# A change to a kernel

A Trainium2 kernel in raw Bass. Each change is traced through the code before it is run; then its result is given, and at the end why.

## The reference

~~~python
import numpy as np
import jax
import jax.numpy as jnp
def _softmax(x, axis=-1):
    return jax.nn.softmax(x, axis=axis)
def _gelu(x):
    return jax.nn.gelu(x, approximate=True)
def _silu(x):
    return jax.nn.silu(x)
def _sigmoid(x):
    return jax.nn.sigmoid(x)
def _layernorm(x, axis=-1, eps=1e-05):
    m = jnp.mean(x, axis=axis, keepdims=True)
    v = jnp.var(x, axis=axis, keepdims=True)
    return (x - m) / jnp.sqrt(v + eps)
def _scatter_add(tgt, idx, src, axis=0):
    return tgt.at[idx].add(src)
def _segment_sum(src, seg, n):
    return jax.ops.segment_sum(src, seg, n)
kernel_name = 'mk_sandwich_d1_jaxref_r2_b83cda'
def setup_inputs(seed: int=0):
    np.random.seed(seed)
    _w = jnp.asarray
    def _L0_attn_setup():
        import jax, jax.numpy as jnp
        import numpy as np
        B, T, D = (2, 1024, 512)
        H = 16
        DH = D // H
        EPS = 1e-06
        def _feature_map(x):
            return jax.nn.elu(x) + 1.0
        key = jax.random.key(seed)
        ks = jax.random.split(key, 9)
        s = 0.02
        return {'x': jax.random.normal(ks[0], (B, T, D), dtype=jnp.float32), 'Wq': jax.random.normal(ks[1], (D, D), dtype=jnp.float32) * s, 'bq': jnp.zeros((D,), dtype=jnp.float32), 'Wk': jax.random.normal(ks[2], (D, D), dtype=jnp.float32) * s, 'bk': jnp.zeros((D,), dtype=jnp.float32), 'Wv': jax.random.normal(ks[3], (D, D), dtype=jnp.float32) * s, 'bv': jnp.zeros((D,), dtype=jnp.float32), 'Wo': jax.random.normal(ks[4], (D, D), dtype=jnp.float32) * s, 'bo': jnp.zeros((D,), dtype=jnp.float32)}
    _L0_attn_in = _L0_attn_setup()
    def _L0_ffn_setup():
        import jax, jax.numpy as jnp
        import numpy as np
        BLOCK_SIZE = 32
        FP6_E2M3_MAX = 7.5
        def _build_fp6_e2m3_grid():
            vals = set()
            for bits in range(64):
                s = bits >> 5 & 1
                e = bits >> 3 & 3
                m = bits & 7
                v = m / 8.0 if e == 0 else (1.0 + m / 8.0) * 2.0 ** (e - 1)
                vals.add(-v if s else v)
            return np.array(sorted(vals), dtype=np.float32)
        _GRID = jnp.asarray(_build_fp6_e2m3_grid())
        def _nearest_on_grid(x, grid):
            idx = jnp.clip(jnp.searchsorted(grid, x), 0, grid.shape[0] - 1)
            idx_lo = jnp.maximum(idx - 1, 0)
            v_hi = grid[idx]
            v_lo = grid[idx_lo]
            return jnp.where(jnp.abs(x - v_lo) <= jnp.abs(x - v_hi), v_lo, v_hi)
        def _mx_quantize(t, eps=1e-30):
            rows, K = t.shape
            blocks = t.reshape(rows, K // BLOCK_SIZE, BLOCK_SIZE)
            scales = jnp.maximum(jnp.max(jnp.abs(blocks), axis=-1) / FP6_E2M3_MAX, eps)
            q = _nearest_on_grid(blocks / scales[..., None], _GRID)
            return (q, scales)
        key = jax.random.key(seed)
        k1, k2, k3 = jax.random.split(key, 3)
        x = jax.random.normal(k1, (8, 4096, 512), dtype=jnp.float32)
        weight = jax.random.normal(k2, (512, 512), dtype=jnp.float32) * 0.02
        bias = jax.random.normal(k3, (512,), dtype=jnp.float32) * 0.02
        return {'x': x, 'weight': weight, 'bias': bias}
    _L0_ffn_in = _L0_ffn_setup()
    _d = {'L0_attn_x': _L0_attn_in['x'], 'L0_attn_Wq': _L0_attn_in['Wq'], 'L0_attn_bq': _L0_attn_in['bq'], 'L0_attn_Wk': _L0_attn_in['Wk'], 'L0_attn_bk': _L0_attn_in['bk'], 'L0_attn_Wv': _L0_attn_in['Wv'], 'L0_attn_bv': _L0_attn_in['bv'], 'L0_attn_Wo': _L0_attn_in['Wo'], 'L0_attn_bo': _L0_attn_in['bo'], 'L0_ffn_weight': _L0_ffn_in['weight'], 'L0_ffn_bias': _L0_ffn_in['bias']}
    _x0 = _d['L0_attn_x']
    _d['L0_attn_x'] = jax.random.normal(jax.random.fold_in(jax.random.key(seed), 1), (4, 4096, 512), dtype=_x0.dtype)
    del _x0
    return _d
def reference(L0_attn_x, L0_attn_Wq, L0_attn_bq, L0_attn_Wk, L0_attn_bk, L0_attn_Wv, L0_attn_bv, L0_attn_Wo, L0_attn_bo, L0_ffn_weight, L0_ffn_bias):
    def _L0_attn_ref(x, Wq, bq, Wk, bk, Wv, bv, Wo, bo):
        import jax, jax.numpy as jnp
        import numpy as np
        B, T, D = (2, 1024, 512)
        H = 16
        DH = D // H
        EPS = 1e-06
        def _feature_map(x):
            return jax.nn.elu(x) + 1.0
        b, t, d = x.shape
        q = (x @ Wq.T + bq).reshape(b, t, H, DH).transpose(0, 2, 1, 3)
        k = (x @ Wk.T + bk).reshape(b, t, H, DH).transpose(0, 2, 1, 3)
        v = (x @ Wv.T + bv).reshape(b, t, H, DH).transpose(0, 2, 1, 3)
        q = _feature_map(q)
        k = _feature_map(k)
        kv = jnp.einsum('bhtd,bhte->bhtde', k, v)
        kv_cum = jnp.cumsum(kv, axis=2)
        numerator = jnp.einsum('bhtd,bhtde->bhte', q, kv_cum)
        k_cum = jnp.cumsum(k, axis=2)
        denominator = jnp.einsum('bhtd,bhtd->bht', q, k_cum)
        denominator = jnp.maximum(denominator, EPS)[..., None]
        out = numerator / denominator
        out = out.transpose(0, 2, 1, 3).reshape(b, t, d)
        return out @ Wo.T + bo
    def _L0_ffn_ref(x, weight, bias):
        import jax, jax.numpy as jnp
        import numpy as np
        BLOCK_SIZE = 32
        FP6_E2M3_MAX = 7.5
        def _build_fp6_e2m3_grid():
            vals = set()
            for bits in range(64):
                s = bits >> 5 & 1
                e = bits >> 3 & 3
                m = bits & 7
                v = m / 8.0 if e == 0 else (1.0 + m / 8.0) * 2.0 ** (e - 1)
                vals.add(-v if s else v)
            return np.array(sorted(vals), dtype=np.float32)
        _GRID = jnp.asarray(_build_fp6_e2m3_grid())
        def _nearest_on_grid(x, grid):
            idx = jnp.clip(jnp.searchsorted(grid, x), 0, grid.shape[0] - 1)
            idx_lo = jnp.maximum(idx - 1, 0)
            v_hi = grid[idx]
            v_lo = grid[idx_lo]
            return jnp.where(jnp.abs(x - v_lo) <= jnp.abs(x - v_hi), v_lo, v_hi)
        def _mx_quantize(t, eps=1e-30):
            rows, K = t.shape
            blocks = t.reshape(rows, K // BLOCK_SIZE, BLOCK_SIZE)
            scales = jnp.maximum(jnp.max(jnp.abs(blocks), axis=-1) / FP6_E2M3_MAX, eps)
            q = _nearest_on_grid(blocks / scales[..., None], _GRID)
            return (q, scales)
        batch_shape = x.shape[:-1]
        in_features = x.shape[-1]
        x2 = x.astype(jnp.float32).reshape(-1, in_features)
        w2 = weight.astype(jnp.float32)
        xq, xs = _mx_quantize(x2)
        wq, ws = _mx_quantize(w2)
        xd = (xq * xs[..., None]).reshape(x2.shape)
        wd = (wq * ws[..., None]).reshape(w2.shape)
        out = xd @ wd.T + bias
        return out.reshape(*batch_shape, -1)
    x = L0_attn_x
    x = x + _layernorm(_L0_attn_ref(_layernorm(x, axis=-1), L0_attn_Wq, L0_attn_bq, L0_attn_Wk, L0_attn_bk, L0_attn_Wv, L0_attn_bv, L0_attn_Wo, L0_attn_bo), axis=-1)
    x = x + _layernorm(_L0_ffn_ref(_layernorm(x, axis=-1), L0_ffn_weight, L0_ffn_bias), axis=-1)
    return x
_drawn_inputs = setup_inputs
def setup_inputs(seed=0):
    import zlib
    import numpy as np
    out = dict(_drawn_inputs(seed))
    spreads = {'L0_attn_bq': (0.0, 2.0),
     'L0_attn_bk': (0.0, 2.0),
     'L0_attn_bv': (0.0, 0.1),
     'L0_attn_bo': (0.0, 0.1)}
    factors = {'L0_attn_Wq': 22.352, 'L0_attn_Wk': 5.803}
    for name, (base, spread) in spreads.items():
        noise = np.random.default_rng([zlib.crc32(name.encode()), seed]).standard_normal(out[name].shape)
        drawn = base * np.exp(spread * noise) if base else spread * noise
        out[name] = jnp.asarray(drawn.astype(out[name].dtype))
    for name, factor in factors.items():
        out[name] = (out[name] * factor).astype(out[name].dtype)
    return out
~~~

## The kernel

This version passes the check below. Parts that the changes do not touch are left out, as marked.

~~~python
from contextlib import ExitStack
import concourse.bass as bass
from concourse import mybir
F32 = mybir.dt.float32
F32R = mybir.dt.float32r
FP8 = mybir.dt.float8e4
ALU = mybir.AluOpType
ACT = mybir.ActivationFunctionType
AX_X = mybir.AxisListType.X
P = 128
NSEQ, LEN, D = 4, 4096, 512
HEADS, DH = 16, 32
G = D // P
HPG = P // DH
TILES = LEN // P
ROWS = NSEQ * P
BLOCK = 32
NBLK = D // BLOCK
FP6_MAX = 7.5
MX_EPS = 1e-30
DEN_EPS = 1e-6
LN_EPS = 1e-5
FP8_SHIFT = 64.0
WORK0, WORK1, DEN, ATT = range(4)
BANK_ORDER = [
# ... lines 26 to 35 left out
BANK_OF = dict(BANK_ORDER)
STAGES = [stage for stage, _ in BANK_ORDER]
HALVES = 2
HROWS = ROWS // HALVES
SEL_END = (HALVES - 1) * 32 + (G - 1) * HPG
# ... lines 41 to 45 left out
def count(tile, n, per=4):
    return tile * per + n + 1
def build(nc, x, wq, wk, wv, wo, wf, bq, bk, bv, bo, bf, consts, out):
    ctx = ExitStack()
    with ctx:
        def sb(name, shape, dt=F32):
            return ctx.enter_context(nc.sbuf_tensor(name, shape, dt))
        def sem(name):
            return ctx.enter_context(nc.semaphore(name))
        w_hi = {m: sb(f"w{m}_hi", [P, G, D], F32R) for m in "qkvof"}
        w_lo = {m: sb(f"w{m}_lo", [P, G, D], F32R) for m in "qkvof"}
        bias_q = sb("bias_q", [P, G])
        bias_k = sb("bias_k", [P, G])
        minus_bias_q = sb("minus_bias_q", [P, G])
        minus_bias_k = sb("minus_bias_k", [P, G])
        bias_v = sb("bias_v", [P, D])
        bias_o = sb("bias_o", [P, D])
        bias_f = sb("bias_f", [P, D])
        ident = sb("ident", [P, P])
        causal = sb("causal", [P, P])
        den_sel = sb("den_sel", [P, SEL_END + P], F32R)
        bc_sel = sb("bc_sel", [P, G, HALVES, P], F32R)
# ... lines 68 to 72 left out
        exp_t = sb("exp_t", [P, 2, ROWS])
        KT = sb("KT", [P, G, ROWS])
        QT = sb("QT", [P, G, ROWS])
        V = sb("V", [P, NSEQ, D])
        kc = sb("kc", [P, G, ROWS])
        carry = sb("carry", [P, G, NSEQ])
# ... lines 79 to 82 left out
        A = sb("A", [P, HPG, G, P])
        S = sb("S", [P, NSEQ, G, P])
# ... lines 85 to 88 left out
        q8 = sb("q8", [P, NSEQ, D], FP8)
        amax = sb("amax", [P, NSEQ, NBLK])
        xs = sb("xs", [P, NSEQ, NBLK])
        rxs = sb("rxs", [P, NSEQ, NBLK])
        xd = sb("xd", [P, D])
# ... lines 94 to 98 left out
        F_PLACE = [0, 1, 0, 2]
# ... lines 100 to 106 left out
        w_amax = sb("w_amax", [P, G * NBLK])
        work = [ctx.enter_context(nc.psum_tensor(f"work{n}", [P, D], F32)) for n in range(2)]
        den_bank = ctx.enter_context(nc.psum_tensor("den_bank", [P, ROWS], F32))
        att_bank_flat = ctx.enter_context(nc.psum_tensor("att_bank", [P, D], F32))
        att_bank = att_bank_flat[:].rearrange("p (g t) -> p g t", g=G)
        score_bank = [ctx.enter_context(nc.psum_tensor(f"score{j}", [P, G, P], F32)) for j in range(HPG)]
        loaded = sem("loaded")
        x_in_loaded = [sem(f"x_in_loaded{n}") for n in range(2)]
        x_res_loaded = [sem(f"x_res_loaded{n}") for n in range(NSEQ)]
        f_place_free = [sem(f"f_place_free{n}") for n in range(3)]
        half_set = sem("half_set")
        w8_set = sem("w8_set")
        passed = sem("passed")
        set_act = sem("set_act")
        set_dve = sem("set_dve")
        set_pe = sem("set_pe")
        x_tr = sem("x_tr")
        k_mm = sem("k_mm")
        q_mm = sem("q_mm")
# ... lines 126 to 154 left out
        v_set = sem("v_set")
# ... lines 156 to 160 left out
        a_set = sem("a_set")
        oT_set = sem("oT_set")
        s_set = sem("s_set")
# ... lines 164 to 177 left out
        r_set = sem("r_set")
        xd_set = sem("xd_set")
        out_set = sem("out_set")
        STAGE = {"k": KT, "q": QT, "v": V, "o": kc}
        W_DRAM = {"k": wk, "q": wq, "v": wv, "o": wo}
        N_SETUP = 4 + 1 + 2 + 3 + 2 + 2
        freed = {"x": (xT_set, 4), "k": (k_act, 4), "q": (q_act, 4), "v": (v_set, 4), "bc": (qn_set, 4),
                 "kn": (kn_set, 4), "st": (s_set, 4), "o": (o_biased, 4), "xd": (xdT_set, 4),
                 "f": (f_biased, 4), "att": (oT_set, 4), "den": (den_clamped, 1)}
        def wait_apart(engine, semaphore, value):
            engine.wait_ge(semaphore, value)
            engine.sem_inc(passed, 1)
        def bank(stage):
            return [work[0], work[1], den_bank, att_bank_flat][BANK_OF[stage]]
        def had_before(stage, here, before):
            at = STAGES.index(stage)
            for back in range(1, at + len(STAGES) + 1):
                turns, other = (at - back) // len(STAGES), STAGES[(at - back) % len(STAGES)]
                if BANK_OF[other] == BANK_OF[stage] and tile_of(other) in (before if turns else here):
                    return other, turns
            return None
        def product_wait(i, g):
            return (kcq_set[g // 2], count(i, g % 2, 2))
        def low_wait(i, g):
            return (kcq_lo_set[g // 2], count(i, g % 2, 2))
# ... lines 203 to 209 left out
        def _(sp):
            for s in f_place_free:
                sp.sem_inc(s, 16)
            for m in "kqvo":
                sp.dma_start(STAGE[m][:], W_DRAM[m]).then_inc(loaded, 16)
            sp.dma_start(A[:].rearrange("p j g t -> p (j g t)"), wf).then_inc(loaded, 16)
            sp.dma_start(bias_q[:], bq).then_inc(loaded, 16)
            sp.dma_start(bias_k[:], bk).then_inc(loaded, 16)
            for dst, src in ((bias_v, bv), (bias_o, bo), (bias_f, bf)):
                sp.dma_start(dst[:], src.to_broadcast([P, D])).then_inc(loaded, 16)
            sp.dma_start(ident[:], consts[:, 0:P]).then_inc(loaded, 16)
            sp.dma_start(causal[:], consts[:, P:2 * P]).then_inc(loaded, 16)
            sp.dma_start(xd[:, 0:SEL_END + P], consts[:, 2 * P:2 * P + SEL_END + P]).then_inc(loaded, 16)
            sp.dma_start(exp_t[:].rearrange("p u r -> p (u r)"),
                         consts[:, 3 * P + SEL_END:3 * P + SEL_END + HALVES * D]).then_inc(loaded, 16)
            def load_x(tile, b):
                slot = b % 2
                if b >= 2:
                    sp.wait_ge(xn_set, count(tile, b - 2))
                elif not (isinstance(tile, int) and tile == 0):
                    sp.wait_ge(xn_set, count(tile - 1, b + 2))
                sp.dma_start(x_in[:, slot, :], x[b, bass.ts(tile, P), :]).then_inc(x_in_loaded[slot], 16)
            def load_res(tile, b):
                if not (isinstance(tile, int) and tile == 0):
                    sp.wait_ge(out_set, count(tile - 1, b))
                sp.dma_start(x_res[:, b, :], x[b, bass.ts(tile, P), :]).then_inc(x_res_loaded[b], 16)
            def store(tile, b):
                sp.wait_ge(out_set, count(tile, b))
                sp.dma_start(out[b, bass.ts(tile, P), :], f_out[b]).then_inc(f_place_free[F_PLACE[b]], 16)
            def turn(i, prev, cur, nxt):
                if nxt:
                    load_x(i + 1, 0)
                    load_x(i + 1, 1)
                for b in range(NSEQ):
                    if prev:
                        store(i - 1, b)
                    if cur:
                        load_res(i, b)
                    if nxt and b >= 2:
                        load_x(i + 1, b)
            for b in range(NSEQ):
                load_x(0, b)
            turn(0, False, True, True)
            with sp.Fori(1, TILES - 1) as i:
                turn(i, True, True, True)
            turn(TILES - 1, True, True, False)
            turn(TILES, True, False, False)
            for place, s in enumerate(f_place_free):
                sp.wait_ge(s, 16 * (1 + F_PLACE.count(place) * TILES))
        @block.tensor
        def _(pe):
            pe.wait_ge(set_dve, 4)
            for g in range(G):
                if g >= 2:
                    pe.wait_ge(set_dve, 4 + g - 1)
                for c in range(G):
                    last = nc.tensor.transpose(work[g % 2][:, c * P:(c + 1) * P],
                                               A[:, c, g, :], ident[:])
                last.then_inc(set_pe, 1)
            pe.wait_ge(set_dve, 9)
            pe.wait_ge(set_act, 1)
            def take(i, stage, here, before):
                found = had_before(stage, here, before)
                if found is None:
                    return
                other, turns = found
                reader, per = freed[other[0]]
                pe.wait_ge(reader, count(i + turns + tile_of(other), other[1], per))
            def product3(dst, st_hi, st_lo, mv_hi, mv_lo, groups=range(G)):
                for c in groups:
                    nc.tensor.matmul(dst, st_hi(c), mv_hi(c), start=(c == 0), stop=False)
# ... lines 281 to 283 left out
            def by_feature(m, g):
                cols = slice(g * P, (g + 1) * P)
                return product3(bank((m, g))[:], lambda c: w_hi[m][:, c, cols], lambda c: w_lo[m][:, c, cols],
                                lambda c: xT_hi[:, c, :], lambda c: xT_lo[:, c, :])
            def by_row(m, b, hi, lo, cols, groups=range(G)):
                return product3(bank((m, b))[:], lambda c: hi[:, c, cols], lambda c: lo[:, c, cols],
                                lambda c: w_hi[m][:, c, :], lambda c: w_lo[m][:, c, :], groups)
            def transposes(stage, src):
                for g in range(G):
                    last = nc.tensor.transpose(bank(stage)[:, g * P:(g + 1) * P], src(g), ident[:])
                return last
            def turn(i, here, before):
                prev, cur, nxt = -1 in here, 0 in here, 1 in here
                def k(g):
                    if cur:
                        take(i, ("k", g), here, before)
                        if g == 0:
                            pe.wait_ge(xT_set, count(i, 3))
                        by_feature("k", g).then_inc(k_mm, 1)
                def q(g):
                    if cur:
                        take(i, ("q", g), here, before)
                        by_feature("q", g).then_inc(q_mm, 1)
                def v(b, c):
                    if cur:
                        if c == 0:
                            take(i, ("v", b), here, before)
                        last = by_row("v", b, xT_hi, xT_lo, slice(b * P, (b + 1) * P), [c])
                        if c == G - 1:
                            last.then_inc(v_mm, 1)
                def den(g):
                    if cur:
                        if g == 0:
                            take(i, ("den", 0), here, before)
                        pe.wait_ge(*low_wait(i, g))
                        for u in range(HALVES):
                            window = SEL_END - 32 * u - HPG * g
                            sel = den_sel[:, window:window + P]
# ... lines 322 to 324 left out
                            last = nc.tensor.matmul(den_bank[:, 0:HROWS], sel, kcq_lo[:, g % 2, half],
                                                    start=False, stop=(g == G - 1 and u == HALVES - 1))
                        last.then_inc(den_mm, 1)
                def bc(g):
                    if cur:
# ... lines 330 to 336 left out
                def scores(b, g):
                    if cur:
# ... lines 339 to 341 left out
                        for j in range(HPG):
# ... lines 343 to 347 left out
                            if g == G - 1:
                                last.then_inc(score_mm, 1)
                def kn(b):
                    if cur:
                        take(i, ("kn", b), here, before)
                        transposes(("kn", b), lambda g: KT[:, g, b * P:(b + 1) * P]).then_inc(kn_tr, 1)
                def attend(b):
                    if cur:
                        pe.wait_ge(a_set, count(i, b * HPG + HPG - 1, 16))
                        pe.wait_ge(v_set, count(i, b))
                        if not isinstance(i, int) or i > 0:
                            pe.wait_ge(s_set, count(i - 1, b))
                        take(i, ("att", b), here, before)
                        for g in range(G):
                            nc.tensor.matmul(att_bank[:, g, :], S[:, b, g, :], QT[:, g, b * P:(b + 1) * P],
                                             start=True, stop=False, skip_group_check=True)
                            for j in range(HPG):
                                feats = slice((g * HPG + j) * DH, (g * HPG + j + 1) * DH)
                                last = nc.tensor.matmul(att_bank[j * DH:(j + 1) * DH, g, :], V[:, b, feats],
                                                        A[:, j, g, :], start=False, stop=True,
                                                        skip_group_check=True)
                        last.then_inc(att_mm, 1)
                def state(b):
                    if cur:
                        take(i, ("st", b), here, before)
                        pe.wait_ge(kn_set, count(i, b))
                        for g in range(G):
                            for j in range(HPG):
                                feats = slice((g * HPG + j) * DH, (g * HPG + j + 1) * DH)
                                last = nc.tensor.matmul(bank(("st", b))[j * DH:(j + 1) * DH, g * DH:(g + 1) * DH],
                                                        Kn[:, feats], V[:, b, feats], start=True, stop=True)
                        last.then_inc(st_mm, 1)
                def x_transposes(b):
                    if nxt:
                        take(i, ("x", b), here, before)
                        pe.wait_ge(xn_set, count(i + 1, b))
                        transposes(("x", b), lambda g: xn[:, g * P:(g + 1) * P]).then_inc(x_tr, 1)
                def o(tile, b):
                    take(i, ("o", b), here, before)
                    pe.wait_ge(oT_set, count(tile, b))
                    by_row("o", b, oT_hi, oT_lo, slice(0, P)).then_inc(o_mm, 1)
                def xd_transposes(b):
                    if prev:
                        take(i, ("xd", b), here, before)
                        pe.wait_ge(xd_set, count(i - 1, b))
                        transposes(("xd", b), lambda g: xd[:, g * P:(g + 1) * P]).then_inc(xd_tr, 1)
                def f(b):
                    if prev:
                        take(i, ("f", b), here, before)
                        pe.wait_ge(xdT_set, count(i - 1, b))
                        by_row("f", b, xdT_hi[b % 2], xdT_lo[b % 2], slice(0, P)).then_inc(f_mm, 1)
                k(0)
# ... lines 400 to 445 left out
                        o(i, b - 1)
                    attend(b)
                    state(b)
            for b in range(NSEQ):
                found = had_before(("x", b), {1}, set())
                if found:
                    pe.wait_ge(xT_set, count(0, found[0][1]))
                pe.wait_ge(xn_set, count(0, b))
                transposes(("x", b), lambda g: xn[:, g * P:(g + 1) * P]).then_inc(x_tr, 1)
            turn(0, {0, 1}, {1})
            with pe.Fori(1, TILES - 1) as i:
                turn(i, {-1, 0, 1}, {-1, 0, 1})
            turn(TILES - 1, {-1, 0}, {-1, 0, 1})
            turn(TILES, {-1}, {-1, 0})
        @block.scalar
        def _(act):
            act.wait_ge(loaded, 16 * N_SETUP)
            for m in "kqvo":
                nc.scalar.copy(w_hi[m][:], STAGE[m][:])
            nc.scalar.copy(den_sel[:], xd[:, 0:SEL_END + P])
            nc.scalar.copy(bc_sel[:].rearrange("p g u c -> p (g u c)"),
                           exp_t[:].rearrange("p u r -> p (u r)")).then_inc(set_act, 1)
            for g in range(G):
                act.wait_ge(set_pe, g + 1)
                nc.scalar.copy(w_hi["f"][:, g, :], work[g % 2][:]).then_inc(set_act, 1)
            def x_hi(tile, b):
                act.wait_ge(x_tr, count(tile, b))
                nc.scalar.copy(xT_hi[:, :, b * P:(b + 1) * P],
                               bank(("x", b))[:].rearrange("p (g t) -> p g t", g=G)).then_inc(xT_hi_set, 1)
            def norm(tile, n, b, dst, src):
                act.wait_ge(rstd_set[n], count(tile, b))
                return nc.scalar.activation(dst, src, ACT.Identity, bias=shift[n][:, b:b + 1],
                                            scale=rs[n][:, b:b + 1])
            def x_norm(tile, b):
                if b > 0:
                    act.wait_ge(x_tr, count(tile, b - 1))
                elif not (isinstance(tile, int) and tile == 0):
                    act.wait_ge(x_tr, count(tile - 1, 3))
                norm(tile, "x", b, xn[:], x_in[:, b % 2, :]).then_inc(xn_set, 1)
            def feature_map(i, m, g, dst, mm, clamped, done, added):
# ... lines 486 to 491 left out
                nc.scalar.activation(dst[:, g, :], bank((m, g))[:], ACT.Relu, bias=bias[:, g:g + 1]).then_inc(done, 1)
                act.wait_ge(clamped, count(i, g))
                nc.scalar.activation(exp_t[:, g % 2, :], exp_t[:, g % 2, :], ACT.Exp,
                                     scale=-1.0).then_inc(exp_done[m], 1)
            def turn(i, prev, cur, nxt):
                def k(g):
                    if cur:
                        if g >= 2:
                            added = (k_set, count(i, g - 2))
                        elif isinstance(i, int) and i == 0:
                            added = None
                        else:
                            added = (q_set, count(i - 1, g + 2))
                        feature_map(i, "k", g, KT, k_mm, k_clamped, k_act, added)
                def q(g):
                    if cur:
                        added = (q_set, count(i, g - 2)) if g >= 2 else (k_set, count(i, g + 2))
                        feature_map(i, "q", g, QT, q_mm, q_clamped, q_act, added)
# ... lines 510 to 580 left out
            for b in range(NSEQ):
                x_norm(0, b)
                x_hi(0, b)
            turn(0, False, True, True)
            with act.Fori(1, TILES - 1) as i:
                turn(i, True, True, True)
            turn(TILES - 1, True, True, False)
            turn(TILES, True, False, False)
        @block.vector
        def _(dve):
            nc.vector.memset(S[:], 0.0)
            nc.vector.memset(carry[:], 0.0)
            dve.wait_ge(loaded, 16 * N_SETUP)
            nc.vector.tensor_scalar(minus_bias_q[:], bias_q[:], -1.0, None, ALU.mult)
            nc.vector.tensor_scalar(minus_bias_k[:], bias_k[:], -1.0, None, ALU.mult)
            wf_blocks = A[:].rearrange("p j g t -> p (j g t)").rearrange("p (n k) -> p n k", k=BLOCK)
            w8 = q8[:].rearrange("p b d -> p (b d)").rearrange("p (n k) -> p n k", k=BLOCK)
            wide = [P, G * NBLK, BLOCK]
            nc.vector.tensor_reduce(w_amax[:], wf_blocks, AX_X, ALU.max, apply_absolute_value=True).then_inc(set_dve, 1)
            dve.wait_ge(set_dve, 1)
            ws = xs[:].rearrange("p b n -> p (b n)")
            rws = rxs[:].rearrange("p b n -> p (b n)")
            nc.vector.tensor_scalar(ws, w_amax[:], FP8_SHIFT / FP6_MAX, FP8_SHIFT * MX_EPS,
                                    ALU.mult, ALU.max).then_inc(set_dve, 1)
            dve.wait_ge(set_dve, 2)
            nc.vector.reciprocal(rws, ws).then_inc(set_dve, 1)
            dve.wait_ge(set_dve, 3)
            nc.vector.tensor_tensor(w8, wf_blocks, rws.unsqueeze(2).to_broadcast(wide), ALU.mult,
                                    saturate=False).then_inc(w8_set, 1)
            dve.wait_ge(w8_set, 1)
            nc.vector.tensor_tensor(wf_blocks, w8, ws.unsqueeze(2).to_broadcast(wide), ALU.mult).then_inc(set_dve, 1)
            for g in range(G):
                dve.wait_ge(set_act, 2 + g)
                nc.vector.tensor_tensor(w_lo["f"][:, g, :], work[g % 2][:], w_hi["f"][:, g, :].bitcast(F32),
                                        ALU.subtract).then_inc(set_dve, 1)
            for m in "kqvo":
                last = nc.vector.tensor_tensor(w_lo[m][:], STAGE[m][:], w_hi[m][:].bitcast(F32), ALU.subtract)
            last.then_inc(set_dve, 1)
            def stats(tile, n, b, src):
                nc.vector.bn_stats(bn[n][:, b, :], src).then_inc(seen[n], 1)
                wait_apart(dve, seen[n], count(tile, b))
                nc.vector.bn_aggr(mv[n][:, b, :], bn[n][:, b, :]).then_inc(joined[n], 1)
                dve.wait_ge(joined[n], count(tile, b))
                nc.vector.tensor_scalar(ve[n][:, b:b + 1], mv[n][:, b, 1:2], LN_EPS, None,
                                        ALU.add).then_inc(var_set[n], 1)
            def x_stats(tile, b):
                dve.wait_ge(x_in_loaded[b % 2], 16 * count(tile, b // 2, 2))
                stats(tile, "x", b, x_in[:, b % 2, :])
            def x_lo(tile, b):
                dve.wait_ge(xT_hi_set, count(tile, b))
                cols = slice(b * P, (b + 1) * P)
                nc.vector.tensor_tensor(xT_lo[:, :, cols], bank(("x", b))[:].rearrange("p (g t) -> p g t", g=G),
                                        xT_hi[:, :, cols].bitcast(F32), ALU.subtract).then_inc(xT_set, 1)
            def turn(i, prev, cur, nxt):
# ... lines 635 to 639 left out
                def scan(g):
                    if cur:
                        dve.wait_ge(k_set, count(i, g))
                        if isinstance(i, int) and i == 0 and g == 0:
                            dve.wait_ge(set_dve, 9)
                        for b in range(NSEQ):
                            cols = slice(b * P, (b + 1) * P)
                            last = nc.vector.tensor_tensor_scan(kc[:, g, cols], KT[:, g, cols], KT[:, g, cols],
                                                                carry[:, g, b:b + 1], ALU.add, ALU.bypass)
                            last.then_inc(scanned, 1)
                        dve.wait_ge(scanned, count(i, g * NSEQ + 3, 16))
                        nc.vector.tensor_copy(carry[:, g, :], kc[:, g, :].rearrange("p (b t) -> p b t", b=NSEQ)
                                              [:, :, P - 1]).then_inc(kc_set, 1)
# ... lines 653 to 710 left out
                def r_stats(tile, b):
                    dve.wait_ge(r_set, count(tile, b))
                    stats(tile, "r", b, x_res[:, b, :])
# ... lines 714 to 731 left out
                        nc.vector.tensor_tensor(xdT_lo[b % 2], bank(("xd", b))[:].rearrange("p (g t) -> p g t", g=G),
                                                xdT_hi[b % 2].bitcast(F32), ALU.subtract).then_inc(xdT_set, 1)
# ... lines 734 to 800 left out
                        x_stats(i + 1, b + 1)
                    if cur and b >= 1:
                        r_stats(i, b - 1)
            for b in range(NSEQ):
                x_stats(0, b)
                x_lo(0, b)
            turn(0, False, True, True)
            with dve.Fori(1, TILES - 1) as i:
                turn(i, True, True, True)
# ... lines 810 to 812 left out
        def _(pool):
            nc.gpsimd.memset(minus_half[:], -0.5).then_inc(half_set, 1)
            pool.wait_ge(half_set, 1)
            def rstd(tile, n, b):
                pool.wait_ge(var_set[n], count(tile, b))
                nc.gpsimd.tensor_tensor(rs[n][:, b:b + 1], ve[n][:, b:b + 1], minus_half[:],
                                        ALU.pow).then_inc(rs_set[n], 1)
                wait_apart(pool, rs_set[n], count(tile, b))
                nc.gpsimd.tensor_scalar(shift[n][:, b:b + 1], mv[n][:, b, 0:1], rs[n][:, b:b + 1], -1.0,
                                        ALU.mult, ALU.mult).then_inc(rstd_set[n], 1)
            def turn(i, prev, cur, nxt):
                def residual(tile, b):
                    pool.wait_ge(x_res_loaded[b], 16 * count(tile, 0, 1))
                    pool.wait_ge(o_normed, count(tile, b))
                    nc.gpsimd.tensor_tensor(x_res[:, b, :], x_res[:, b, :], o_buf[:, b % 2, :],
                                            ALU.add).then_inc(r_set, 1)
# ... lines 829 to 848 left out
                def output(b):
                    if prev:
                        pool.wait_ge(f_normed, count(i - 1, b))
                        nc.gpsimd.tensor_tensor(f_out[b], f_out[b], x_res[:, b, :],
                                                ALU.add).then_inc(out_set, 1)
# ... lines 854 to 876 left out
                output(2)
                if prev:
                    rstd(i - 1, "f", 3)
                output(3)
                for b in range(1, NSEQ):
                    if nxt:
                        rstd(i + 1, "x", b)
                    if cur and b >= 2:
                        rstd(i, "r", b - 2)
                    if cur:
                        rstd(i, "o", b - 1)
                        residual(i, b - 1)
            for b in range(NSEQ):
                rstd(0, "x", b)
            turn(0, False, True, True)
            with pool.Fori(1, TILES - 1) as i:
                turn(i, True, True, True)
            turn(TILES - 1, True, True, False)
            turn(TILES, True, False, False)
def shape_constants(np):
    ident = np.eye(P, dtype=np.float32)
    causal = np.triu(np.ones((P, P), np.float32))
# ... lines 899 to 907 left out
def kernel(L0_attn_x, L0_attn_Wq, L0_attn_bq, L0_attn_Wk, L0_attn_bk, L0_attn_Wv, L0_attn_bv,
# ... lines 909 to 912 left out
    def input_major(w):
        return np.ascontiguousarray(np.asarray(w).T.reshape(G, P, D).transpose(1, 0, 2))
    def row(v):
        return np.asarray(v).reshape(1, D)
    def by_group(v):
        return np.ascontiguousarray(np.asarray(v).reshape(G, P).T)
# ... lines 919 to 928 left out
    args = [nc.dram_tensor(f"in_{n}", a.shape, F32, kind="ExternalInput").ap() for n, a in arrays.items()]
    out = nc.dram_tensor("out", (NSEQ, LEN, D), F32, kind="ExternalOutput").ap()
# ... lines 931 to 934 left out
~~~

## The check

Each version is built for the chip and then run in the instruction-level simulator with its race detector on. The run must end, and the outputs must be finite and agree with the reference within bounds. A version can fail by a data race, a semaphore race, a deadlock, NaN or inf, wrong values, a read of memory that it has not written, or a refusal by the build. The simulator fills memory that was never written with NaN and refuses most reads of bytes that still belong to an earlier tile.

## Change 1, to the kernel above

~~~diff
--- before.py
+++ after.py
@@ -110,16 +110,24 @@
         att_bank_flat = ctx.enter_context(nc.psum_tensor("att_bank", [P, D], F32))
         att_bank = att_bank_flat[:].rearrange("p (g t) -> p g t", g=G)
         score_bank = [ctx.enter_context(nc.psum_tensor(f"score{j}", [P, G, P], F32)) for j in range(HPG)]
-        loaded = sem("loaded")
+        wf_loaded = sem("wf_loaded")
+        w_loaded = {m: sem(f"w_loaded_{m}") for m in "kqvo"}
+        small_loaded = sem("small_loaded")
         x_in_loaded = [sem(f"x_in_loaded{n}") for n in range(2)]
         x_res_loaded = [sem(f"x_res_loaded{n}") for n in range(NSEQ)]
         f_place_free = [sem(f"f_place_free{n}") for n in range(3)]
         half_set = sem("half_set")
         w8_set = sem("w8_set")
         passed = sem("passed")
-        set_act = sem("set_act")
-        set_dve = sem("set_dve")
-        set_pe = sem("set_pe")
+        w_hi_set = sem("w_hi_set")
+        w_lo_set = sem("w_lo_set")
+        wf_quantised = sem("wf_quantised")
+        wf_tr = sem("wf_tr")
+        wf_hi_set = sem("wf_hi_set")
+        wf_lo_set = sem("wf_lo_set")
+        minus_set = sem("minus_set")
+        sel_set = sem("sel_set")
+        state_zeroed = sem("state_zeroed")
         x_tr = sem("x_tr")
         k_mm = sem("k_mm")
         q_mm = sem("q_mm")
@@ -178,9 +186,10 @@
         r_set = sem("r_set")
         xd_set = sem("xd_set")
         out_set = sem("out_set")
+        wf_bank = [den_bank, att_bank_flat]
         STAGE = {"k": KT, "q": QT, "v": V, "o": kc}
         W_DRAM = {"k": wk, "q": wq, "v": wv, "o": wo}
-        N_SETUP = 4 + 1 + 2 + 3 + 2 + 2
+        N_WF, N_SMALL = 2, 8
         freed = {"x": (xT_set, 4), "k": (k_act, 4), "q": (q_act, 4), "v": (v_set, 4), "bc": (qn_set, 4),
                  "kn": (kn_set, 4), "st": (s_set, 4), "o": (o_biased, 4), "xd": (xdT_set, 4),
                  "f": (f_biased, 4), "att": (oT_set, 4), "den": (den_clamped, 1)}
@@ -210,18 +219,6 @@
         def _(sp):
             for s in f_place_free:
                 sp.sem_inc(s, 16)
-            for m in "kqvo":
-                sp.dma_start(STAGE[m][:], W_DRAM[m]).then_inc(loaded, 16)
-            sp.dma_start(A[:].rearrange("p j g t -> p (j g t)"), wf).then_inc(loaded, 16)
-            sp.dma_start(bias_q[:], bq).then_inc(loaded, 16)
-            sp.dma_start(bias_k[:], bk).then_inc(loaded, 16)
-            for dst, src in ((bias_v, bv), (bias_o, bo), (bias_f, bf)):
-                sp.dma_start(dst[:], src.to_broadcast([P, D])).then_inc(loaded, 16)
-            sp.dma_start(ident[:], consts[:, 0:P]).then_inc(loaded, 16)
-            sp.dma_start(causal[:], consts[:, P:2 * P]).then_inc(loaded, 16)
-            sp.dma_start(xd[:, 0:SEL_END + P], consts[:, 2 * P:2 * P + SEL_END + P]).then_inc(loaded, 16)
-            sp.dma_start(exp_t[:].rearrange("p u r -> p (u r)"),
-                         consts[:, 3 * P + SEL_END:3 * P + SEL_END + HALVES * D]).then_inc(loaded, 16)
             def load_x(tile, b):
                 slot = b % 2
                 if b >= 2:
@@ -247,8 +244,26 @@
                         load_res(i, b)
                     if nxt and b >= 2:
                         load_x(i + 1, b)
-            for b in range(NSEQ):
-                load_x(0, b)
+            def load(dst, src, signal):
+                sp.dma_start(dst, src).then_inc(signal, 16)
+            load_x(0, 0)
+            load_x(0, 1)
+            load(ident[:], consts[:, 0:P], wf_loaded)
+            load(A[:].rearrange("p j g t -> p (j g t)"), wf, wf_loaded)
+            load(STAGE["k"][:], W_DRAM["k"], w_loaded["k"])
+            load(bias_q[:], bq, small_loaded)
+            load(bias_k[:], bk, small_loaded)
+            load_x(0, 2)
+            load_x(0, 3)
+            load(STAGE["q"][:], W_DRAM["q"], w_loaded["q"])
+            load(causal[:], consts[:, P:2 * P], small_loaded)
+            load(xd[:, 0:SEL_END + P], consts[:, 2 * P:3 * P + SEL_END], small_loaded)
+            load(exp_t[:].rearrange("p u r -> p (u r)"),
+                 consts[:, 3 * P + SEL_END:3 * P + SEL_END + HALVES * D], small_loaded)
+            for dst, src in ((bias_v, bv), (bias_o, bo), (bias_f, bf)):
+                load(dst[:], src.to_broadcast([P, D]), small_loaded)
+            load(STAGE["v"][:], W_DRAM["v"], w_loaded["v"])
+            load(STAGE["o"][:], W_DRAM["o"], w_loaded["o"])
             turn(0, False, True, True)
             with sp.Fori(1, TILES - 1) as i:
                 turn(i, True, True, True)
@@ -258,16 +273,6 @@
                 sp.wait_ge(s, 16 * (1 + F_PLACE.count(place) * TILES))
         @block.tensor
         def _(pe):
-            pe.wait_ge(set_dve, 4)
-            for g in range(G):
-                if g >= 2:
-                    pe.wait_ge(set_dve, 4 + g - 1)
-                for c in range(G):
-                    last = nc.tensor.transpose(work[g % 2][:, c * P:(c + 1) * P],
-                                               A[:, c, g, :], ident[:])
-                last.then_inc(set_pe, 1)
-            pe.wait_ge(set_dve, 9)
-            pe.wait_ge(set_act, 1)
             def take(i, stage, here, before):
                 found = had_before(stage, here, before)
                 if found is None:
@@ -292,6 +297,9 @@
                 for g in range(G):
                     last = nc.tensor.transpose(bank(stage)[:, g * P:(g + 1) * P], src(g), ident[:])
                 return last
+            def weights(i, m):
+                if isinstance(i, int) and i == 0:
+                    pe.wait_ge(w_lo_set, 1 + "kqvo".index(m))
             def turn(i, here, before):
                 prev, cur, nxt = -1 in here, 0 in here, 1 in here
                 def k(g):
@@ -299,15 +307,18 @@
                         take(i, ("k", g), here, before)
                         if g == 0:
                             pe.wait_ge(xT_set, count(i, 3))
+                            weights(i, "k")
                         by_feature("k", g).then_inc(k_mm, 1)
                 def q(g):
                     if cur:
                         take(i, ("q", g), here, before)
+                        weights(i, "q")
                         by_feature("q", g).then_inc(q_mm, 1)
                 def v(b, c):
                     if cur:
                         if c == 0:
                             take(i, ("v", b), here, before)
+                            weights(i, "v")
                         last = by_row("v", b, xT_hi, xT_lo, slice(b * P, (b + 1) * P), [c])
                         if c == G - 1:
                             last.then_inc(v_mm, 1)
@@ -315,6 +326,9 @@
                     if cur:
                         if g == 0:
                             take(i, ("den", 0), here, before)
+                            if isinstance(i, int) and i == 0:
+                                pe.wait_ge(sel_set, 1)
+                                pe.wait_ge(wf_lo_set, G)
                         pe.wait_ge(*low_wait(i, g))
                         for u in range(HALVES):
                             window = SEL_END - 32 * u - HPG * g
@@ -353,14 +367,17 @@
                         transposes(("kn", b), lambda g: KT[:, g, b * P:(b + 1) * P]).then_inc(kn_tr, 1)
                 def attend(b):
                     if cur:
-                        pe.wait_ge(a_set, count(i, b * HPG + HPG - 1, 16))
-                        pe.wait_ge(v_set, count(i, b))
-                        if not isinstance(i, int) or i > 0:
+                        take(i, ("att", b), here, before)
+                        if isinstance(i, int) and i == 0:
+                            pe.wait_ge(state_zeroed, 2)
+                        else:
                             pe.wait_ge(s_set, count(i - 1, b))
-                        take(i, ("att", b), here, before)
                         for g in range(G):
                             nc.tensor.matmul(att_bank[:, g, :], S[:, b, g, :], QT[:, g, b * P:(b + 1) * P],
                                              start=True, stop=False, skip_group_check=True)
+                        pe.wait_ge(a_set, count(i, b * HPG + HPG - 1, 16))
+                        pe.wait_ge(v_set, count(i, b))
+                        for g in range(G):
                             for j in range(HPG):
                                 feats = slice((g * HPG + j) * DH, (g * HPG + j + 1) * DH)
                                 last = nc.tensor.matmul(att_bank[j * DH:(j + 1) * DH, g, :], V[:, b, feats],
@@ -385,6 +402,7 @@
                 def o(tile, b):
                     take(i, ("o", b), here, before)
                     pe.wait_ge(oT_set, count(tile, b))
+                    weights(i, "o")
                     by_row("o", b, oT_hi, oT_lo, slice(0, P)).then_inc(o_mm, 1)
                 def xd_transposes(b):
                     if prev:
@@ -446,12 +464,20 @@
                         o(i, b - 1)
                     attend(b)
                     state(b)
+            pe.wait_ge(wf_loaded, 16 * N_WF)
             for b in range(NSEQ):
                 found = had_before(("x", b), {1}, set())
                 if found:
                     pe.wait_ge(xT_set, count(0, found[0][1]))
                 pe.wait_ge(xn_set, count(0, b))
                 transposes(("x", b), lambda g: xn[:, g * P:(g + 1) * P]).then_inc(x_tr, 1)
+            pe.wait_ge(wf_quantised, 4)
+            for g in range(G):
+                if g >= 2:
+                    pe.wait_ge(wf_lo_set, g - 1)
+                for c in range(G):
+                    last = nc.tensor.transpose(wf_bank[g % 2][:, c * P:(c + 1) * P], A[:, c, g, :], ident[:])
+                last.then_inc(wf_tr, 1)
             turn(0, {0, 1}, {1})
             with pe.Fori(1, TILES - 1) as i:
                 turn(i, {-1, 0, 1}, {-1, 0, 1})
@@ -459,15 +485,9 @@
             turn(TILES, {-1}, {-1, 0})
         @block.scalar
         def _(act):
-            act.wait_ge(loaded, 16 * N_SETUP)
-            for m in "kqvo":
-                nc.scalar.copy(w_hi[m][:], STAGE[m][:])
-            nc.scalar.copy(den_sel[:], xd[:, 0:SEL_END + P])
-            nc.scalar.copy(bc_sel[:].rearrange("p g u c -> p (g u c)"),
-                           exp_t[:].rearrange("p u r -> p (u r)")).then_inc(set_act, 1)
-            for g in range(G):
-                act.wait_ge(set_pe, g + 1)
-                nc.scalar.copy(w_hi["f"][:, g, :], work[g % 2][:]).then_inc(set_act, 1)
+            def high(m):
+                act.wait_ge(w_loaded[m], 16)
+                nc.scalar.copy(w_hi[m][:], STAGE[m][:]).then_inc(w_hi_set, 1)
             def x_hi(tile, b):
                 act.wait_ge(x_tr, count(tile, b))
                 nc.scalar.copy(xT_hi[:, :, b * P:(b + 1) * P],
@@ -499,7 +519,7 @@
                         if g >= 2:
                             added = (k_set, count(i, g - 2))
                         elif isinstance(i, int) and i == 0:
-                            added = None
+                            added = (sel_set, 1)
                         else:
                             added = (q_set, count(i - 1, g + 2))
                         feature_map(i, "k", g, KT, k_mm, k_clamped, k_act, added)
@@ -581,6 +601,19 @@
             for b in range(NSEQ):
                 x_norm(0, b)
                 x_hi(0, b)
+                if b == 1:
+                    high("k")
+            act.wait_ge(minus_set, 1)
+            for g in range(G):
+                act.wait_ge(wf_tr, g + 1)
+                nc.scalar.copy(w_hi["f"][:, g, :], wf_bank[g % 2][:]).then_inc(wf_hi_set, 1)
+            high("q")
+            act.wait_ge(small_loaded, 16 * N_SMALL)
+            nc.scalar.copy(den_sel[:], xd[:, 0:SEL_END + P])
+            nc.scalar.copy(bc_sel[:].rearrange("p g u c -> p (g u c)"),
+                           exp_t[:].rearrange("p u r -> p (u r)")).then_inc(sel_set, 1)
+            high("v")
+            high("o")
             turn(0, False, True, True)
             with act.Fori(1, TILES - 1) as i:
                 turn(i, True, True, True)
@@ -588,34 +621,30 @@
             turn(TILES, True, False, False)
         @block.vector
         def _(dve):
-            nc.vector.memset(S[:], 0.0)
-            nc.vector.memset(carry[:], 0.0)
-            dve.wait_ge(loaded, 16 * N_SETUP)
-            nc.vector.tensor_scalar(minus_bias_q[:], bias_q[:], -1.0, None, ALU.mult)
-            nc.vector.tensor_scalar(minus_bias_k[:], bias_k[:], -1.0, None, ALU.mult)
-            wf_blocks = A[:].rearrange("p j g t -> p (j g t)").rearrange("p (n k) -> p n k", k=BLOCK)
-            w8 = q8[:].rearrange("p b d -> p (b d)").rearrange("p (n k) -> p n k", k=BLOCK)
-            wide = [P, G * NBLK, BLOCK]
-            nc.vector.tensor_reduce(w_amax[:], wf_blocks, AX_X, ALU.max, apply_absolute_value=True).then_inc(set_dve, 1)
-            dve.wait_ge(set_dve, 1)
-            ws = xs[:].rearrange("p b n -> p (b n)")
-            rws = rxs[:].rearrange("p b n -> p (b n)")
-            nc.vector.tensor_scalar(ws, w_amax[:], FP8_SHIFT / FP6_MAX, FP8_SHIFT * MX_EPS,
-                                    ALU.mult, ALU.max).then_inc(set_dve, 1)
-            dve.wait_ge(set_dve, 2)
-            nc.vector.reciprocal(rws, ws).then_inc(set_dve, 1)
-            dve.wait_ge(set_dve, 3)
-            nc.vector.tensor_tensor(w8, wf_blocks, rws.unsqueeze(2).to_broadcast(wide), ALU.mult,
-                                    saturate=False).then_inc(w8_set, 1)
-            dve.wait_ge(w8_set, 1)
-            nc.vector.tensor_tensor(wf_blocks, w8, ws.unsqueeze(2).to_broadcast(wide), ALU.mult).then_inc(set_dve, 1)
-            for g in range(G):
-                dve.wait_ge(set_act, 2 + g)
-                nc.vector.tensor_tensor(w_lo["f"][:, g, :], work[g % 2][:], w_hi["f"][:, g, :].bitcast(F32),
-                                        ALU.subtract).then_inc(set_dve, 1)
-            for m in "kqvo":
-                last = nc.vector.tensor_tensor(w_lo[m][:], STAGE[m][:], w_hi[m][:].bitcast(F32), ALU.subtract)
-            last.then_inc(set_dve, 1)
+            def low(m):
+                dve.wait_ge(w_hi_set, 1 + "kqvo".index(m))
+                nc.vector.tensor_tensor(w_lo[m][:], STAGE[m][:], w_hi[m][:].bitcast(F32),
+                                        ALU.subtract).then_inc(w_lo_set, 1)
+            def quantise_wf():
+                dve.wait_ge(wf_loaded, 16 * N_WF)
+                wf_blocks = A[:].rearrange("p j g t -> p (j g t)").rearrange("p (n k) -> p n k", k=BLOCK)
+                w8 = q8[:].rearrange("p b d -> p (b d)").rearrange("p (n k) -> p n k", k=BLOCK)
+                wide = [P, G * NBLK, BLOCK]
+                nc.vector.tensor_reduce(w_amax[:], wf_blocks, AX_X, ALU.max,
+                                        apply_absolute_value=True).then_inc(wf_quantised, 1)
+                dve.wait_ge(wf_quantised, 1)
+                ws = xs[:].rearrange("p b n -> p (b n)")
+                rws = rxs[:].rearrange("p b n -> p (b n)")
+                nc.vector.tensor_scalar(ws, w_amax[:], FP8_SHIFT / FP6_MAX, FP8_SHIFT * MX_EPS,
+                                        ALU.mult, ALU.max).then_inc(wf_quantised, 1)
+                dve.wait_ge(wf_quantised, 2)
+                nc.vector.reciprocal(rws, ws).then_inc(wf_quantised, 1)
+                dve.wait_ge(wf_quantised, 3)
+                nc.vector.tensor_tensor(w8, wf_blocks, rws.unsqueeze(2).to_broadcast(wide), ALU.mult,
+                                        saturate=False).then_inc(w8_set, 1)
+                dve.wait_ge(w8_set, 1)
+                nc.vector.tensor_tensor(wf_blocks, w8, ws.unsqueeze(2).to_broadcast(wide),
+                                        ALU.mult).then_inc(wf_quantised, 1)
             def stats(tile, n, b, src):
                 nc.vector.bn_stats(bn[n][:, b, :], src).then_inc(seen[n], 1)
                 wait_apart(dve, seen[n], count(tile, b))
@@ -641,7 +670,7 @@
                     if cur:
                         dve.wait_ge(k_set, count(i, g))
                         if isinstance(i, int) and i == 0 and g == 0:
-                            dve.wait_ge(set_dve, 9)
+                            dve.wait_ge(state_zeroed, 2)
                         for b in range(NSEQ):
                             cols = slice(b * P, (b + 1) * P)
                             last = nc.vector.tensor_tensor_scan(kc[:, g, cols], KT[:, g, cols], KT[:, g, cols],
@@ -801,9 +830,26 @@
                         x_stats(i + 1, b + 1)
                     if cur and b >= 1:
                         r_stats(i, b - 1)
-            for b in range(NSEQ):
-                x_stats(0, b)
-                x_lo(0, b)
+            x_stats(0, 0)
+            x_stats(0, 1)
+            x_lo(0, 0)
+            x_lo(0, 1)
+            quantise_wf()
+            x_stats(0, 2)
+            x_stats(0, 3)
+            x_lo(0, 2)
+            x_lo(0, 3)
+            dve.wait_ge(small_loaded, 16 * N_SMALL)
+            nc.vector.tensor_scalar(minus_bias_q[:], bias_q[:], -1.0, None, ALU.mult)
+            nc.vector.tensor_scalar(minus_bias_k[:], bias_k[:], -1.0, None, ALU.mult).then_inc(minus_set, 1)
+            low("k")
+            for g in range(G):
+                dve.wait_ge(wf_hi_set, 1 + g)
+                nc.vector.tensor_tensor(w_lo["f"][:, g, :], wf_bank[g % 2][:], w_hi["f"][:, g, :].bitcast(F32),
+                                        ALU.subtract).then_inc(wf_lo_set, 1)
+            low("q")
+            low("v")
+            low("o")
             turn(0, False, True, True)
             with dve.Fori(1, TILES - 1) as i:
                 turn(i, True, True, True)
@@ -877,9 +923,11 @@
                 output(2)
                 if prev:
                     rstd(i - 1, "f", 3)
+                if nxt:
+                    rstd(i + 1, "x", 1)
                 output(3)
                 for b in range(1, NSEQ):
-                    if nxt:
+                    if nxt and b > 1:
                         rstd(i + 1, "x", b)
                     if cur and b >= 2:
                         rstd(i, "r", b - 2)
@@ -888,6 +936,8 @@
                         residual(i, b - 1)
             for b in range(NSEQ):
                 rstd(0, "x", b)
+            nc.gpsimd.memset(S[:], 0.0).then_inc(state_zeroed, 1)
+            nc.gpsimd.memset(carry[:], 0.0).then_inc(state_zeroed, 1)
             turn(0, False, True, True)
             with pool.Fori(1, TILES - 1) as i:
                 turn(i, True, True, True)
~~~

### Trace

1. Hunks in diff order.
   - `loaded` becomes `wf_loaded`, four `w_loaded`, `small_loaded`. `set_act`, `set_dve`, `set_pe` become nine semaphores.
   - `wf_bank = [den_bank, att_bank_flat]` replaces `work` for the feed-forward weight transposes. `N_WF, N_SMALL = 2, 8`.
   - SP: loads reordered and mixed with `load_x(0, b)`.
   - PE: setup moved after the first `x` transposes; `weights(i, m)` waits; `sel_set` and `wf_lo_set` waits in `den`; `attend` split into two loops over g with its waits moved.
   - ACT: `high(m)`, wf copies and `sel_set` copies placed around `x_norm`/`x_hi`; `added = (sel_set, 1)` at tile 0.
   - DVE: `low(m)`, `quantise_wf`, new prologue order; scan waits `state_zeroed`.
   - Pool: `rstd(i + 1, "x", 1)` moved ahead of `output(3)`; memsets of S and carry moved here.

2. Load counts. `wf_loaded` gets ident and A: 2 × 16 = 32, waited as `16 * N_WF`. `small_loaded` gets bias_q, bias_k, causal, xd, exp_t and three row biases: 8 × 16 = 128, waited in full. Each `w_loaded[m]` has one DMA and a wait of 16. The xd source `2 * P:3 * P + SEL_END` has the same width as `0:SEL_END + P`. Every wait is for the full total, so no partial completion can satisfy one.

3. Can the SP order deadlock? `load_x(0, 2)` waits `xn_set` >= 1. That needs x_in slot 0, DVE stats, Pool `rstd(0,"x",0)` and ACT `x_norm(0,0)`; none needs a later load. `load_x(0, 3)` waits 2: `x_norm(0,1)` needs `x_tr` 1, and PE needs `wf_loaded` 32, both loads issued earlier. ACT's `high("k")` after b = 1 needs the k load, also earlier. DVE reaches `x_stats(0,2)` after `quantise_wf`, which needs only `wf_loaded`. No cycle.

4. The wf chain. PE waits `wf_quantised` 4 and transposes g = 0 into den_bank, g = 1 into att_bank. ACT copies after `wf_tr` g+1, having passed `minus_set` 1. DVE subtracts after `wf_hi_set` 1+g. g = 2 waits `wf_lo_set` 1 and g = 3 waits 2, so each bank is reused only after DVE has finished with it. DVE sets `minus_set` before its wf loop. `w_hi_set` 1 comes from `high("k")`, before ACT's wf loop. This proceeds.

5. First later users of these two banks. `den` at tile 0, g = 0, waits `wf_lo_set` 4. `q` waits `w_lo_set` 2, which `low("q")` increments after DVE's wf loop. `k(0)` waits only `w_lo_set` 1. Whether any `k` or `x` stage lives in DEN or ATT is in the omitted BANK_ORDER; it stays open.

6. Staged weights. KT is read by `high("k")` and `low("k")`, and overwritten by the Relu after `k_mm`, which follows PE's `w_lo_set` 1. QT follows value 2 and V value 3. These are ordered through semaphores.
   kc holds wo until `low("o")`. The removed `dve.wait_ge(set_dve, 9)` before the first scan also covered that read. Now the scan waits `k_set` 1 and `state_zeroed` 2. Is kc overwritten too early? `high("o")` is read on ACT before `w_hi_set` 4, which DVE waited for. `low("o")` is an earlier instruction on DVE, whose queue the Trainium skill's PSUM page calls strict FIFO. The hazard is a read followed by a write on the same engine; the scan's wait for `k_set` 1 covers it if that increment comes from a DVE instruction after `low("o")`. A small residual doubt is kept, since the clamp lines between are left out.

7. Selectors and staging. `den_sel` and `bc_sel` are set before `sel_set` 1; PE waits for it in `den(0)` at tile 0. exp_t is refilled only after `added = (sel_set, 1)`, passed to `feature_map`, whose use of it is partly left out. A is overwritten by masked scores, which follow PE's scores, behind PE's wf transposes. xd is rewritten only at turn 1.

8. S and carry. Pool memsets both in SBUF, legal for that engine, and increments `state_zeroed` twice; both consumers wait 2. DVE's scan waits it for carry. PE's `attend` waits it for S at tile 0, and later S updates follow `st_mm`, issued after that wait.

9. `attend`, waits moved. The S by QT products now precede the `a_set` and `v_set` waits. They read QT and S. S is covered by `state_zeroed` or `s_set`. QT after normalisation was presumably waited for by `scores` on PE, whose first lines are left out; not decided here.

10. `attend`, loop split. `att_bank_flat` is [P, D] F32: 512 × 4 = 2048 bytes, one whole bank. `att_bank[:, g, :]` is columns 128g to 128g+127 of it. Before: for each g, `start=True` on the S product, then four `start=False` products, then the next g. Each group was finished before the next `start=True`.
    Now: four products run with `start=True`, then sixteen with `start=False, stop=True`. Does the bank's state survive? The PSUM page of the Trainium skill states that a first-in-group matmul clears the written bits, not the data, over the whole 2 KiB bank on the quadrants it writes, then sets them for its own columns. The output has 128 partitions, so all four quadrants are cleared.
    - After g = 0: bits set on columns 0–127.
    - After g = 1: cleared everywhere, set on 128–255.
    - After g = 2: set on 256–383 only.
    - After g = 3: set on 384–511 only.

    Then g = 0, j = 0 writes partitions 0–31, columns 0–127 with `start=False`. The bit is clear, so it overwrites. The S product is lost there. The j = 1, 2, 3 products write other quadrants, each clear, and overwrite too. The same holds for g = 1 and 2. Only g = 3 adds.

11. Trips. Tile 0: S is zero, so the lost part is zero and the result is right. Tile 1: S holds the sum of k times v over 128 rows, and twelve of sixteen heads (g = 0, 1, 2) keep only the part inside the tile. Tile 31: those heads lose the contribution of 3968 earlier rows, nearly the whole numerator, while the denominator uses the full `carry`. `skip_group_check=True` stands on both matmuls, so the group check is switched off. Nothing becomes non-finite: the data is merely overwritten. The layer norm after the output projection does not hide it, since heads are scaled unequally and rows differ.

12. Pool reorder. `rstd(i + 1, "x", 1)` keeps its place among the x calls (0, 1, 2, 3), so counts on `rs_set` are unchanged. It waits DVE's `x_stats(i + 1, 1)`, which needs `x_in_loaded[1]`, loaded early by SP. DVE's exact position is in left-out lines; no printed line makes it depend on `output(3)`.

13. Weighing. The prologue's semaphores close on the printed lines, apart from the unseen bank map and the kc hazard, both only possible faults. The split in `attend` is certain on every schedule: interleaved accumulation groups in one bank lose the first term in g = 0 to 2 from tile 1 on. The forecast is finite, wrong outputs.

Verdict before the run: it gives wrong values (chance of passing: 12 in 100).

### Result

The version gave wrong values.

~~~text
output 0 (4, 4096, 512): relative error 2.343e-01 (under 2e-2 is asked for); farthest at (2, 131, 109): -1.8400827646255493 for -0.08916416764259338
~~~

## Trying a fix

Step 10 found it: each later `start=True` clears the bank's written bits for the earlier groups. Output 0's error 2.343e-01 exceeds 2e-2, and its farthest row 131 lies in tile 1, as step 11 expects. Only g = 0 may start; a full revert would undo the hoisting.

~~~diff
--- before.py
+++ after.py
@@ -375,5 +375,5 @@
                         for g in range(G):
                             nc.tensor.matmul(att_bank[:, g, :], S[:, b, g, :], QT[:, g, b * P:(b + 1) * P],
-                                             start=True, stop=False, skip_group_check=True)
+                                             start=(g == 0), stop=False, skip_group_check=True)
                         pe.wait_ge(a_set, count(i, b * HPG + HPG - 1, 16))
                         pe.wait_ge(v_set, count(i, b))
~~~

The g = 0 product clears all four quadrants of the bank; the products for g = 1 to 3 then find their disjoint columns clear, overwrite and set them. All sixteen later products add. No wait or count changes. The remaining risk is a second fault in left-out lines, such as the ordering of QT before the hoisted products; the reported result names only wrong values, so that is unlikely. Chance of passing: 93 in 100.

The patched version passed the check.

The run confirms that the flag alone turns the wrong values into a pass; the patched version was not run on a chip. The patch cures the fault and gives up no part of the change: all four state products still precede the `a_set` and `v_set` waits. Rejoining the two loops over `g` would also mend it, at the cost of that hoisting. That the early `QT` read is safe leans on left-out lines.

## Why change 1 failed

The rule comes from the Trainium skill's PSUM page: a matmul with the start flag clears the written bits, not the data, over the whole bank on the quadrants it writes, and a later one without it overwrites wherever the bit is clear.

Before the change the same flags were safe, because each group's four `j` products followed its own `start=True` product, before the next clear. By the page a chip would also return wrong sums without an error; no chip was run.

The trace in hindsight. The forecast was right. Step 10 decided it, and step 11 foretold finite errors from tile 1 on. The message names row 131, which lies in tile 1; that tile 0 is clean follows from the code and is not shown by the message. Its counts hold: twelve of sixteen heads, and 31 × 128 = 3968 rows. Steps 5, 6, 7, 9 and 12 leaned on left-out lines. The patched version differs from the failing one only in the `start` flag, so the doubts on the bank map, `kc` and the early `QT` read caused no failure in the simulator.

To carry over. Splitting or reordering a loop of accumulation groups can leave several of them open at once in one PSUM bank. On a quadrant that they share, no start flag may fall while another group there still has products to add. Where the groups write disjoint columns, it is enough that the first matmul there carries the flag.
